# A change to a kernel

A Trainium2 kernel in raw Bass. Each change is traced through the code before it is run; then its result is given, and at the end why.

## The inputs

From the reference program:

~~~python
kernel_name = 'mk_decoder_preln_d1_seqx_r4_38fb36'
~~~

The reference program's inputs, by name, type and shape:

~~~text
x: float32 [8, 256, 256]
ctx_1024: float32 [8, 256, 256]
L0_attn_WA: float32 [256, 256]
L0_attn_WB: float32 [256, 256]
L0_attn_WAf: float32 [256, 256]
L0_attn_WBf: float32 [256, 256]
L0_attn_w1: float32 [1, 256]
L0_attn_w2: float32 [1, 256]
L0_attn_b: float32 [1]
L0_attn_Wc: float32 [1, 256]
L0_xattn_Wq: float32 [256, 256]
L0_xattn_Wk: float32 [256, 256]
L0_xattn_Wv: float32 [256, 256]
L0_ffn_norm_scale: float32 [256]
L0_ffn_w_router: float32 [8, 256]
L0_ffn_w_up: float32 [8, 1408, 256]
L0_ffn_w_down: float32 [8, 256, 704]
~~~

## The kernel

This version passes the check below. Parts that the changes do not touch are left out, as marked.

~~~python
import concourse.bass as bass
from concourse import mybir
from contextlib import ExitStack
P = 128
NBATCH = 8
SEQ = 256
D = 256
NT = NBATCH * SEQ // P
NE = 8
H = 704
HA = 512
HB = H - HA
NH = 6
HLAST = H - (NH - 1) * P
NHS = 2 * NH - 1
UPC = 2 * 2 * H
DNC = NH * D
DNH = DNC // 2
EXP = UPC + DNC
UNIFORM, MIXED = 2 * NT, NE // 2
NSLOT = UNIFORM + MIXED
TAB = UNIFORM + 2 * MIXED + NE
# ... lines 23 to 32 left out
                  (("before", P), ("key", NT * NE), ("restart", P), ("steps", P), ("tileno", 40 * NE),
                   ("column", P), ("starts", NSLOT), ("tokno", 2 * NT), ("padrow", 1))):
# ... lines 35 to 40 left out
def build(nc, x, ctxT, wproj, wproj2, w1, w2, gbias, wq, wk, wv, nscale, wr, wup, wdn, consts, consts_b, consts2, xrow_hbm, out):
    fp32, fp16, bf16, i32 = mybir.dt.float32, mybir.dt.float16, mybir.dt.bfloat16, mybir.dt.int32
    ALU, ACT, AX = mybir.AluOpType, mybir.ActivationFunctionType, mybir.AxisListType
    ds = bass.ds
    (at_const, n_const), (at_const_b, n_const_b), (at_route, n_route) = const_layout()
    ctx = ExitStack()
    with ctx:
        def sb(name, shape, dt=fp32):
            return ctx.enter_context(nc.sbuf_tensor(name, shape, dt))
        def sem(name):
            return ctx.enter_context(nc.semaphore(name))
        expert_w = sb("expert_w", [P, (NE + 1) * EXP])
        split_w = expert_w[:, :].bitcast(fp16)
# ... lines 54 to 59 left out
        cst_b = sb("cst_b", [P, n_const_b])
        front = sb("front", [P, 2 * W1 + 3 * 512 + 2 + 2 * NE + 1])
# ... lines 62 to 68 left out
        arena = sb("arena", [P, 8104])
        def view(base, lo, *shape):
            n = 1
            for s in shape:
                n *= s
            v = base[:, lo:lo + n]
            if len(shape) == 2:
                v = v.rearrange("p (a b) -> p a b", a=shape[0])
            if len(shape) == 3:
                v = v.rearrange("p (a b c) -> p a b c", a=shape[0], b=shape[1])
            return v
# ... lines 80 to 85 left out
        ident = const("ident")
# ... lines 87 to 98 left out
        inv_fro, dn_scale = inverse[:, 0:NE], inverse[:, NE:2 * NE]
        up_scale, h_scale, y_scale, descale, descale2 = (view(scales, NE * n, NE * w) for n, w in ((7, 2), (9, 1), (10, 1), (11, 1), (12, 1)))
# ... lines 101 to 103 left out
        def route(name):
            lo, hi = at_route[name]
            return cst2[:, lo:hi]
# ... lines 107 to 155 left out
        before16, ones16 = (view(arena, 128 * 13 + 64 * n, P // 2).bitcast(fp16) for n in range(2))
        vec = 128 * 14
        m1, km1, m2, km2, esum, rsum = (view(arena, vec + NT * n, NT) for n in range(6))
        posf = view(arena, vec + 8 * NT, 2 * NT)
# ... lines 160 to 166 stand in the diff
        entry = view(arena, o, 8)
        first_key, first_expert = view(arena, o + 8, 2).bitcast(i32), view(arena, o + 10, 2).bitcast(i32)
        token, past_uniform, past_all = (mix_descale[:, n:n + 1] for n in range(3))
        o += 16
        place = view(arena, o, 2 * TAB)
        o += 2 * TAB
# ... lines 173 to 176 left out
        in_tile = view(arena, o, NT * NSLOT).bitcast(fp16).rearrange("p (a n) -> p a n", n=NSLOT)
        o += NT * NSLOT
        in_col = view(arena, o, NT * P).bitcast(fp16).rearrange("p (a n) -> p a n", n=P)
        empty = view(arena, 7700, NSLOT)
        minus_tok, distance = view(arena, 7740, 2 * NT), view(arena, 7772, P)
# ... lines 182 to 190 stand in the diff
        xsT = view(arena, 1120, 2, 2 * P).bitcast(fp16).rearrange("p s (c n) -> p s c n", c=4)
        sg = view(arena, 1728, H)
        hh = view(arena, 2432, H)
        hT = view(arena, 3136, H).bitcast(fp16).rearrange("p (c n) -> p c n", c=NHS)
        yt = view(arena, 3904, 2, D)
        hs = view(arena, 4416, H).bitcast(fp16)
        hs_high, hs_low_tail, hs_low4, hs_low = hs[:, 0:H], hs[:, H:H + HLAST], hs[:, H + HLAST:H + HLAST + P], hs[:, 2 * H - HA:2 * H]
        pair_scale = view(arena, 5120, NSLOT)
        same_row = view(arena, 5840 + 2 * TAB + UPC // 2, MIXED, P)
        row_diag, y_mixed = view(squares_f, 0, MIXED, P), view(squares_f, MIXED * P, D)
        bank = [ctx.enter_context(nc.psum_tensor(f"bank{i}", [P, 512], fp32)) for i in range(8)]
        s_cst = sem("constants_loaded")
        s_fw = sem("front_weights_loaded")
        s_gns, s_ones = sem("gate_bias_and_norm_scale_loaded"), sem("ones_and_last_loaded")
# ... lines 205 to 212 stand in the diff
        s_sq, s_fro, s_scl = sem("squares_summed"), sem("norms_ready"), sem("weight_scale_step")
# ... lines 214 to 218 left out
        s_hi, s_lo = sem("weights_high_ready"), sem("weights_low_ready")
# ... lines 220 to 251 left out
        s_rc = sem("routing_constants_copied")
        s_ex = sem("exponents_ready")
        s_cnt = sem("counts_ready")
        s_prob, s_te = sem("probabilities_ready"), sem("tile_experts_ready")
# ... lines 256 to 262 left out
        s_up = sem("up_part_ready")
# ... lines 264 to 266 left out
        s_y, s_yt = sem("y_ready"), sem("y_copied")
# ... lines 268 to 277 left out
        def steps(eng, step, n, lo, hi):
            for t in range(lo):
                step(t // 2, t % 2, t)
            if hi > lo:
                with eng.Fori(lo // 2, hi // 2) as it:
                    step(it, 0, lo)
                    step(it, 1, lo + 1)
            for t in range(hi, n):
                step(t // 2, t % 2, t)
        def raw_up(region, c):
            at_c = region * EXP + c * 2 * H
            return expert_w[:, at_c:at_c + 2 * H]
# ... lines 290 to 305 stand in the diff
            return 16 * n
        def dn_at(c, low):
# ... lines 308 to 320 stand in the diff
        B_STEPS = (NBATCH + 4, 4, 8)
        @block.sync
        def _(sp):
            def load_x(b):
                sp.dma_start(rows[:, 2 * b:2 * b + 2, :], x[b].rearrange("(j p) n -> p j n", p=P)).then_inc(s_x[b], 16)
            load_x(0)
            first = at_const["ones"][0]
            sp.dma_start(cst[:, 0:first], consts[:, 0:first]).then_inc(s_cst, 16)
            for dst, src in ((w1_s, w1.partition_broadcast(P)), (w2_s, w2.partition_broadcast(P))):
                sp.dma_start(dst, src).then_inc(s_fw, 16)
            sp.dma_start(cst[:, first:n_const], consts[:, first:n_const]).then_inc(s_ones, 16)
            def load_up(e):
                sp.dma_start(expert_w[:, (e + 1) * EXP:(e + 1) * EXP + UPC], wup[e]).then_inc(s_upw[e], 16)
# ... lines 334 to 345 left out
            def load_down(e):
                dst, tail = raw_dn(e + 1), (NH - 1) * D
# ... lines 348 to 357 left out
            def step_b(it, k, r):
                if 2 <= r < NBATCH:
                    b, _, slot = at(it, k, 0)
                    sp.wait_ge(s_V, b - 1)
                    load_ctx(b, slot)
                    load_down(r)
                if r == NBATCH:
                    sp.wait_ge(s_V, NBATCH)
                    sp.dma_start(cst2, consts2).then_inc(s_cst2, 16)
                if live(r, 3, NBATCH):
                    b, _, _ = at(it, k, 3)
                    sp.wait_ge(s_xl, b + 1)
                    sp.dma_start(xrow_hbm[ds(b * SEQ, SEQ), 0:D].rearrange("(j p) n -> p j n", p=P),
                                 xrow_f[b % 2].rearrange("p (j n) -> p j n", j=2)).then_inc(s_row[b % 2], 16)
                    sp.wait_ge(s_x2s, b + 1)
                    sp.dma_start(out[ds(b * SEQ, SEQ), :].rearrange("(j p) n -> p j n", p=P), rows[:, ds(b * 2, 2), :]).then_inc(s_out0, 16)
            steps(sp, step_b, B_STEPS[0], B_STEPS[0], B_STEPS[0])
            sp.wait_ge(s_prob, 1)
# ... lines 376 to 418 stand in the diff
                            copy_half_up(q, c)
                    if HALF_DOWN_AFTER[q] == i:
                        copy_half_down(q)
            sp.wait_ge(s_add, added(NSLOT))
        @block.scalar
        def _(act):
            for dst, src in ((wb_s[:, :, 0:D], wproj), (wbf_s[:, :, 0:D], wproj2)):
                act.dma_start(dst, src).then_inc(s_fw, 16)
            act.wait_ge(s_cst, 16)
            nc.scalar.activation(spare[:, 1:2], const("mhalf")[:, 0:1], ACT.Sigmoid)
            nc.scalar.activation(ident16[:, :], ident, ACT.Copy).then_inc(s_sc, 1)
            def up_square(n, order):
                act.wait_ge(s_upw[n // 2], 16)
                if order:
                    act.wait_ge(s_sq, order)
# ... lines 434 to 440 left out
            def step_a(it, k, r):
                if r == 2:
                    act.wait_ge(s_gns, 32)
                if live(r, 1, NBATCH):
                    b, _, slot = at(it, k, 1)
# ... lines 446 to 456 left out
                if live(r, 1, NBATCH):
                    b, _, slot = at(it, k, 1)
# ... lines 459 to 464 left out
                if live(r, 2, NBATCH):
                    b, _, slot = at(it, k, 2)
# ... lines 467 to 483 left out
            def step_b(it, k, r):
                if live(r, 0, NBATCH):
                    b, _, _ = at(it, k, 0)
# ... lines 487 to 493 left out
                if live(r, 1, NBATCH):
                    b, _, slot = at(it, k, 1)
# ... lines 496 to 502 left out
                if live(r, 0, NBATCH):
                    b, _, _ = at(it, k, 0)
# ... lines 505 to 509 left out
                if live(r, 3, NBATCH):
                    b, _, slot = at(it, k, 3)
# ... lines 512 to 519 left out
                    nc.scalar.activation(xnT, bank[1][:, :].rearrange("p (c n) -> p c n", c=2),
                                         ACT.Copy).then_inc(s_xnT, 1)
# ... lines 522 to 525 left out
                    for j in range(2):
                        row = rows[:, ds(b * 2 + j, 1), :].squeeze(1)
                        last = nc.scalar.activation(row, row, ACT.Identity, bias=nb3[:, slot, j:j + 1],
                                                    scale=ve3[:, slot, 0, j:j + 1])
# ... lines 530 to 534 left out
                    down_square(r, NE + 2 * r + 1)
            steps(act, step_b, B_STEPS[0], B_STEPS[0], B_STEPS[0])
# ... lines 537 to 558 stand in the diff
            for slot in range(2):
                act.wait_ge(s_row[slot], 16 * NBATCH // 2)
            for n in range(DVE_COLS, 2 * NT):
# ... lines 562 to 564 left out
                nc.scalar.activation(distance, column, ACT.Abs, bias=slot_col[:, n:n + 1], scale=-1.0).then_inc(s_dist, 1)
                act.wait_ge(s_dist, m + 1)
                nc.scalar.activation(in_col[:, n], distance, ACT.Relu, bias=route("tokno")[:, n:n + 1],
                                     scale=minus_tok[:, n:n + 1]).then_inc(s_acol, 1)
            act.wait_ge(s_first_e, 1)
# ... lines 570 to 576 stand in the diff
            act.wait_ge(s_first, 1)
            nc.scalar.activation(xsT[:, 0], hT_bank[0][:, 0:4], ACT.Copy).then_inc(s_xsT[0], 16)
            act.wait_ge(s_te, 1)
            def step_e(it, k, r):
# ... lines 581 to 583 left out
                if live(r, 3, NSLOT):
                    j = i - 2
                    act.wait_ge(s_y, j + 1)
# ... lines 587 to 589 left out
                    if mixed(j):
                        nc.scalar.activation(y_mixed, bank[6 + j % 2][:, 0:D], ACT.Copy, scale=pair_scale[:, j:j + 1]).then_inc(s_ym, 1)
                    else:
                        nc.scalar.activation(yt[:, j % 2], bank[6 + j % 2][:, 0:D], ACT.Copy,
                                             scale=pair_scale[:, j:j + 1]).then_inc(s_yt, 1)
                if live(r, 1, NSLOT):
# ... lines 596 to 604 left out
                    nc.scalar.activation(sg[:, 0:HA], bank[0][:, 0:HA], ACT.Silu, scale=gate_scale).then_inc(s_sg, 1)
                if live(r, 2, NSLOT):
                    act.wait_ge(s_trh, i)
                    if r >= 3:
                        act.wait_ge(s_y, i - 1)
                    nc.scalar.activation(hT[:, 8:NHS], hT_bank[1], ACT.Copy).then_inc(s_hTb, 1)
                if live(r, 3, NSLOT) and mixed(j):
                    act.wait_ge(s_merged, ORDER[j] - UNIFORM + 1)
# ... lines 613 to 623 stand in the diff
                        act.wait_ge(s_h, 2 * i)
                    nc.scalar.activation(sg[:, HA:H], bank[2][:, 0:HB], ACT.Silu, scale=tail_scale).then_inc(s_sg, 1)
                if live(r, 1, NSLOT):
                    act.wait_ge(s_h, 2 * i + 1)
                    nc.scalar.activation(hs_high[:, 0:HA], hh[:, 0:HA], ACT.Copy).then_inc(s_hhi, 1)
# ... lines 629 to 635 stand in the diff
            pool.memset(uT[:, :, 0:1], 0.0)
            pool.memset(uT[:, :, SEQ:SEQ + 1], 0.0).then_inc(s_zero, 1)
# ... lines 638 to 642 left out
            def step_a(it, k, r):
                if live(r, 0, NBATCH):
                    b, _, slot = at(it, k, 0)
# ... lines 646 to 653 left out
                if live(r, 1, NBATCH):
                    b, _, slot = at(it, k, 1)
# ... lines 656 to 659 left out
                if r >= NBATCH:
                    m, lo, hi = r - NBATCH, (0, NT - 4, NT - 2)[r - NBATCH], (NT - 4, NT - 2, NT)[r - NBATCH]
# ... lines 662 to 668 left out
            def step_b(it, k, r):
# ... lines 670 to 672 left out
                if live(r, 1, NBATCH):
                    b, _, slot = at(it, k, 1)
# ... lines 675 to 679 left out
                if live(r, 3, NBATCH) and r != NBATCH + 2:
                    b, _, slot = at(it, k, 3)
                    pool.wait_ge(s_xh, b + 1)
                    nc.gpsimd.tensor_tensor(xrow[slot][:, :, D:2 * D], xn, xrow[slot][:, :, 0:D], ALU.subtract).then_inc(s_xl, 1)
                if live(r, 2, NBATCH):
                    b, _, slot = at(it, k, 2)
# ... lines 686 to 728 left out
        def _(dve):
# ... lines 730 to 734 left out
            def step_a(it, k, r):
# ... lines 736 to 751 left out
                if r == 0:
                    dve.wait_ge(s_fw, 64)
                    for n, (w, ww) in enumerate(((wb_s, w1_s), (wbf_s, w2_s))):
                        for c in range(2):
                            last = V.tensor_tensor_reduce(out=bank[6 + n][:, c * D:(c + 1) * D], in0=w[:, c, 0:D], in1=ww,
                                                          scale=1.0, scalar=0.0, op0=ALU.mult, op1=ALU.add, accum_out=w[:, c, D:D + 1])
# ... lines 758 to 764 left out
                if live(r, 3, NBATCH):
                    b, _, slot = at(it, k, 3)
# ... lines 767 to 784 left out
                if live(r, 1, NBATCH):
                    b, _, slot = at(it, k, 1)
# ... lines 787 to 799 left out
            dve.wait_ge(s_fwb, 64)
# ... lines 801 to 815 stand in the diff
                dve.wait_ge(s_O, NBATCH)
                V.tensor_scalar(column, route("column"), -1.0, None, ALU.mult).then_inc(s_rc, 1)
                V.tensor_copy(before16, route("before")).then_inc(s_rc, 1)
# ... lines 819 to 824 stand in the diff
                V.tensor_tensor_scan(count, const("ones"), const("ones"), -1.0, ALU.mult, ALU.add).then_inc(s_ent, 1)
                dve.wait_ge(s_ent, 1)
                V.tensor_tensor(number, count, ident, ALU.mult).then_inc(s_ent, 1)
                dve.wait_ge(s_ent, 2)
                V.tensor_reduce(token, number, AX.X, ALU.add).then_inc(s_ent, 1)
                dve.wait_ge(s_ent, 3)
                V.tensor_scalar(past_uniform, token, float(UNIFORM + MIXED), None, ALU.is_ge).then_inc(s_ent, 1)
                V.tensor_scalar(past_all, token, float(UNIFORM + 2 * MIXED), 1000.0, ALU.is_ge, ALU.mult).then_inc(s_ent, 1)
                V.tensor_scalar(entry_rank, token, -float(UNIFORM + 2 * MIXED), 0.0, ALU.add, ALU.max).then_inc(s_ent, 1)
                V.tensor_scalar(upper, token, float(P // 2), None, ALU.is_ge).then_inc(s_ent, 1)
                V.tensor_scalar(pad_row, token, float(PADROW), None, ALU.add).then_inc(s_ent, 1)
                dve.wait_ge(s_ent, 8)
                V.scalar_tensor_tensor(out=entry_slot, in0=past_uniform, scalar=-float(MIXED), in1=token, op0=ALU.mult, op1=ALU.add).then_inc(s_ent, 1)
                dve.wait_ge(s_ent, 9)
                V.tensor_tensor(entry_slot, entry_slot, past_all, ALU.subtract).then_inc(s_ent, 1)
# ... lines 840 to 858 left out
            def rotate(it, k, r, n, ready, rotated, read, dst, cos, sin):
                b, _, slot = at(it, k, 1)
                src = bank[2 + n][:, :].rearrange("p (m n) -> p m n", m=2)
# ... lines 862 to 870 left out
            def retention(it, k, r):
                b, _, _ = at(it, k, 2)
# ... lines 873 to 876 left out
            def step_b(it, k, r):
# ... lines 878 to 891 left out
                if live(r, 3, NBATCH):
                    b, _, slot = at(it, k, 3)
# ... lines 894 to 905 left out
                if live(r, 2, NBATCH):
                    b, _, slot = at(it, k, 2)
# ... lines 908 to 928 left out
            def link(ins):
                done[0] += 1
                ins.then_inc(s_rd, 1)
                dve.wait_ge(s_rd, done[0])
# ... lines 933 to 939 stand in the diff
            link(V.scalar_tensor_tensor(out=key1, in0=dsc, scalar=0.0, in1=key, op0=ALU.is_ge, op1=ALU.mult))
            link(V.tensor_reduce(km1, key1, AX.X, ALU.max))
            link(V.tensor_tensor(hot[:, 0], key1, wide(km1), ALU.is_equal))
            link(V.scalar_tensor_tensor(out=s2, in0=hot[:, 0], scalar=-1e30, in1=dsc, op0=ALU.mult, op1=ALU.add))
            link(V.tensor_reduce(m2, s2, AX.X, ALU.max))
            link(V.tensor_tensor(key2, s2, wide(m2), ALU.is_equal))
# ... lines 946 to 962 left out
            link(V.scalar_tensor_tensor(out=order, in0=whole, scalar=float(NE) / P, in1=route("key")[:, 0:NE], op0=ALU.mult, op1=ALU.add))
# ... lines 964 to 989 left out
            for n in range(DVE_COLS):
                V.tensor_scalar(in_col[:, n], column, slot_col[:, n:n + 1], route("tokno")[:, n:n + 1],
                                ALU.is_equal, ALU.mult).then_inc(s_col32, 1)
            link(V.tensor_reduce(entry[:, 0:1], order, AX.X, ALU.max))
            link(V.tensor_scalar(first_key[:, 0:1], entry[:, 0:1], -1.0, None, ALU.add))
# ... lines 995 to 997 left out
            V.tensor_scalar(take_idx[:, :], table, -1.0, 0.0, ALU.add, ALU.max).then_inc(s_take, 1)
# ... lines 999 to 1016 stand in the diff
            def scale_pairs(i):
                dve.wait_ge(s_xs[i % 2], 16 * (i // 2) + 16)
                if not mixed(i):
                    e = load_expert(slot_expert, ORDER[i])
                    V.tensor_tensor(pair_scale[:, i:i + 1], xs_row[:, i % 2, ds(e + D, 1)], y_scale[:, ds(e, 1)],
# ... lines 1022 to 1024 left out
                for m in range(2):
                    e = load_expert(slot_expert, ORDER[i] + m * MIXED)
                    part = slice(m * P // 2, (m + 1) * P // 2)
                    last = V.tensor_tensor(pair_scale[part, i:i + 1], xs_row[part, i % 2, ds(e + D, 1)], mix_y[part, q:q + 1], ALU.mult)
                last.then_inc(s_ps, 1)
            dve.wait_ge(s_first_e, 1)
# ... lines 1031 to 1037 stand in the diff
                i = r - 1
                if live(r, 2, NSLOT):
                    dve.wait_ge(s_trh, i)
                    if r >= 3:
                        dve.wait_ge(s_y, i - 1)
                    V.tensor_copy(hT[:, 0:8], hT_bank[0]).then_inc(s_hTa, 1)
                if live(r, 1, NSLOT):
# ... lines 1045 to 1048 left out
                    for q, (src, cols) in enumerate(((bank[1][:, 0:HA], slice(0, HA)), (bank[2][:, HB:2 * HB], slice(HA, H)))):
                        dve.wait_ge(s_sg, 2 * i + q + 1)
                        dve.wait_ge(s_up, 3 * i + q + 2)
# ... lines 1052 to 1055 left out
                if live(r, 1, NSLOT):
                    dve.wait_ge(s_hhi, 2 * i + 1)
                    V.tensor_tensor(hs_low, hh[:, 0:HA], hs_high[:, 0:HA], ALU.subtract).then_inc(s_hlo, 1)
                    dve.wait_ge(s_hhi, 2 * i + 2)
                    V.tensor_tensor(hs_low4, hh[:, HA:HA + P], hs_high[:, HA:HA + P], ALU.subtract)
                    V.tensor_tensor(hs_low_tail, hh[:, HA + P:H], hs_high[:, HA + P:H], ALU.subtract).then_inc(s_hlo, 1)
                if live(r, 0, NSLOT) and r > 0:
# ... lines 1063 to 1074 stand in the diff
                        e = load_expert(slot_expert, UNIFORM + m * MIXED + q)
                        part = slice(m * P // 2, (m + 1) * P // 2)
# ... lines 1077 to 1088 stand in the diff
                    V.tensor_scalar(to_pad, half_rows, -1.0, pad_row, ALU.mult, ALU.add).then_inc(s_half, 1)
                    dve.wait_ge(s_half, 4)
                    V.tensor_reduce(twice, same_row, AX.X, ALU.add).then_inc(s_half, 1)
# ... lines 1092 to 1099 left out
        def _(pe):
            T = nc.tensor
# ... lines 1102 to 1112 left out
            def project(slot, j):
                dst = bank[2 + 2 * slot + j][:, 0:W1]
# ... lines 1115 to 1122 left out
            def step_a(it, k, r):
                if live(r, 2, NBATCH):
                    b, _, slot = at(it, k, 2)
# ... lines 1126 to 1132 left out
                if live(r, 1, NBATCH):
                    b, _, slot = at(it, k, 1)
# ... lines 1135 to 1140 left out
                if live(r, 2, NBATCH):
                    _, _, slot = at(it, k, 2)
# ... lines 1143 to 1174 left out
            def step_b(it, k, r):
# ... lines 1176 to 1191 left out
                if live(r, 1, NBATCH):
                    b, _, slot = at(it, k, 1)
# ... lines 1194 to 1212 left out
                if live(r, 0, NBATCH):
                    b, _, _ = at(it, k, 0)
# ... lines 1215 to 1218 left out
                if live(r, 2, NBATCH):
                    b, _, slot = at(it, k, 2)
# ... lines 1221 to 1226 left out
                    T.matmul(bank[6][:, D:2 * D], retT[:, SEQ:SEQ + P], vt[:, slot, 1], start=False, stop=True).then_inc(s_O, 1)
                if live(r, 3, NBATCH):
                    b, _, _ = at(it, k, 3)
# ... lines 1230 to 1236 left out
                if r == NBATCH:
                    pe.wait_ge(s_sq, 3 * NE)
# ... lines 1239 to 1245 stand in the diff
            T.matmul(bank[0][:, 0:NE], before16, of_partition, start=True, stop=True).then_inc(s_cnt, 1)
# ... lines 1247 to 1258 left out
            T.matmul(bank[6][:, 0:2 * TAB], const("ones"), place, start=True, stop=True).then_inc(s_place, 1)
            keep_clock(1)
            pe.wait_ge(s_xs[0], 16)
            for c in range(4):
                last = T.transpose(hT_bank[0][:, c], xs[:, 0, c * P:(c + 1) * P], ident16[:, :])
            last.then_inc(s_first, 1)
            pe.wait_ge(s_te, 1)
# ... lines 1266 to 1272 stand in the diff
                        between()
                    if w and not c and lows:
                        pe.wait_ge(s_lo, lows)
                    flags = dict(start=m == 0, stop=m == len(products) - 1)
                    x = xsT[:, i % 2, 2 * a + c]
# ... lines 1278 to 1284 stand in the diff
            def down(j, home):
                y = bank[6 + j % 2][:, 0:D]
                pairs = [(c, c, w) for c in range(NH - 1) for w in range(2)]
                pairs += [(NH if c == NH - 2 else NH + 1 + c, c, 0) for c in range(NH - 1)] + [(NH - 1, NH - 1, 0), (NH - 1, NH - 1, 1)]
                pairs.sort(key=lambda v: v[1])
                for m, (block, c, w) in enumerate(pairs):
                    flags = dict(start=m == 0, stop=m == len(pairs) - 1)
                    h = hT[:, block]
# ... lines 1293 to 1299 stand in the diff
            home = {}
            def load_next_home(i):
                home[i] = load_home(i)
            load_next_home(0)
            def step_e(it, k, r):
                i = r - 1
                if live(r, 1, NSLOT):
                    lows = None
                    if i in FIRST_SLOT:
                        n = FIRST_SLOT.index(i)
                        pe.wait_ge(s_hi, 2 * n + 2)
                        lows = 2 * n + 4 if n else 2
                    if mixed(i):
                        pe.wait_ge(s_hup[ORDER[i] - UNIFORM], 32)
# ... lines 1314 to 1326 left out
                if live(r, 3, NSLOT) and mixed(i - 2):
                    q = ORDER[i - 2] - UNIFORM
                    pe.wait_ge(s_ym, q + 1)
                    if q == 0:
                        pe.wait_ge(s_half, 3)
# ... lines 1332 to 1338 stand in the diff
                    up(i, home[i], 1, HA, HA, 4 if i == 0 else None, (lambda: load_next_home(r)) if r < NSLOT else None)
                    if r >= 2:
                        pe.wait_ge(s_h, 2 * i)
                    up(i, home[i], 2, 2 * HA, 2 * HB)
                if live(r, 2, NSLOT):
                    j = i - 1
                    if j in FIRST_SLOT:
                        pe.wait_ge(s_dlo, 2 * FIRST_SLOT.index(j) + 2)
                    if mixed(j):
                        pe.wait_ge(s_hdn[ORDER[j] - UNIFORM], 16)
# ... lines 1349 to 1354 left out
def constants():
# ... lines 1356 to 1358 left out
    def put(arr, at, name, v):
        lo, hi = at[name]
# ... lines 1361 to 1370 left out
    scale = base[:, None] ** (u[None] / np.float32(512.0))
# ... lines 1372 to 1380 left out
    put(b, at2, "key", np.tile(NE - np.arange(NE), NT)[None])
# ... lines 1382 to 1401 left out
    cst, cst_b, cst2 = constants()
# ... lines 1403 to 1431 left out
~~~

## The check

Each version is built for the chip and then run in the instruction-level simulator with its race detector on. The run must end, and the outputs must be finite and agree with the reference within bounds. A version can fail by a data race, a semaphore race, a deadlock, NaN or inf, wrong values, a read of memory that it has not written, or a refusal by the build. The simulator fills memory that was never written with NaN and refuses most reads of bytes that still belong to an earlier tile.

## Change 1, to the kernel above

~~~diff
--- before.py
+++ after.py
@@ -160,7 +160,7 @@
         slot_at, slot_col = view(arena, vec + 18 * NT, 2 * NT), view(arena, vec + 6 * NT, 2 * NT)
         column = view(arena, vec + 12 * NT, 64).bitcast(fp16)
         o = vec + 20 * NT
-        (whole, order, odd, before_tail, half_no, tail, last_row, half_key, rank, expert_no) = (view(arena, o + NE * n, NE) for n in range(10))
+        (whole, order, odd, before_tail, half_no, tail, last_row, half_key, rank, expert_no, next_rank, expert_region) = (view(arena, o + NE * n, NE) for n in range(12))
         o += 12 * NE
         ahead, found = view(arena, o, 2, NE, NE), view(arena, o + 2 * NE * NE, 2, NE)
         o += 2 * NE * NE + 2 * NE
@@ -182,9 +182,8 @@
         assert o + NT * P <= 7700
         slot_expert = view(arena, 5840, TAB).bitcast(i32)[0:1]
         slot_home = view(arena, 5840 + TAB, TAB).bitcast(i32)[0:1]
-        half_up = [[split_w[:, NE * 2 * EXP + c * UPC:NE * 2 * EXP + (c + 1) * UPC] for c in range(2)],
-                   [cst_b[:, 0:UPC // 2].bitcast(fp16), view(arena, 5840 + 2 * TAB, UPC // 2).bitcast(fp16)]]
-        half_dn = [split_w[:, NE * 2 * EXP + 2 * UPC:NE * 2 * EXP + 2 * UPC + 2 * DNC], front[:, 0:DNC].bitcast(fp16)]
+        half_up = [cst_b[:, 0:UPC // 2].bitcast(fp16), view(arena, 5840 + 2 * TAB, UPC // 2).bitcast(fp16)]
+        half_dn = front[:, 0:DNC].bitcast(fp16)
         assert 5840 + 2 * TAB + UPC // 2 + MIXED * P <= 8104 and MIXED * P + D <= DNC // 2
         xs_row = view(arena, 0, 2, XROW)
         xs = view(arena, 0, 2 * XROW).bitcast(fp16).rearrange("p (s n) -> p s n", s=2)
@@ -205,8 +204,6 @@
         s_fwb, s_cstb = sem("stage_b_weights_loaded"), sem("stage_b_constants_loaded")
         s_upw = [sem(f"up_weights_loaded_{e}") for e in range(NE)]
         s_dnw = [sem(f"down_weights_loaded_{e}") for e in range(NE)]
-        s_fup = [[sem(f"up_weights_fetched_{k}_{c}") for c in range(2)] for k in range(2)]
-        s_fdn = [sem(f"down_weights_fetched_{k}") for k in range(2)]
         s_hup = [sem(f"half_up_weights_copied_{q}") for q in range(MIXED)]
         s_hdn = [sem(f"half_down_weights_copied_{q}") for q in range(MIXED)]
         s_dhi, s_dlo = sem("down_high_ready"), sem("down_low_ready")
@@ -290,16 +287,16 @@
         def raw_dn(region, h=None):
             at_h = region * EXP + UPC
             return expert_w[:, at_h:at_h + DNC] if h is None else expert_w[:, at_h + h * DNH:at_h + (h + 1) * DNH]
-        def up_source(k, c, e):
-            return raw_up(k + 1, c) if k else expert_w[:, ds(e * EXP + (EXP + c * 2 * H), 2 * H)]
-        def dn_source(k, h, e):
-            return raw_dn(k + 1, h) if k else expert_w[:, ds(e * EXP + (EXP + UPC + h * DNH), DNH)]
-        def up_part(k, c, low):
-            at_c = k * 2 * EXP + c * UPC + low * 2 * H
-            return split_w[:, at_c:at_c + 2 * H]
-        def dn_part(k, h, low):
-            at_h = k * 2 * EXP + 2 * UPC + h * DNC + low * DNH
-            return split_w[:, at_h:at_h + DNH]
+        def up_source(c, e, lo=0, n=2 * H):
+            return expert_w[:, ds(e * EXP + (EXP + c * 2 * H + lo), n)]
+        def dn_source(h, e):
+            return expert_w[:, ds(e * EXP + (EXP + UPC + h * DNH), DNH)]
+        def up_part(c, low, home, lo=0, n=2 * H):
+            at_c = c * UPC + low * 2 * H + lo
+            return split_w[:, at_c:at_c + n] if home is None else split_w[:, ds(home + at_c, n)]
+        def dn_part(h, low, home):
+            at_h = 2 * UPC + h * DNC + low * DNH
+            return split_w[:, at_h:at_h + DNH] if home is None else split_w[:, ds(home + at_h, DNH)]
         def mixed(i):
             return ORDER[i] >= UNIFORM
         def added(n):
@@ -308,13 +305,15 @@
             return 2 * UPC + (c // 3) * DNC + low * DNH + (c % 3) * D
         MARK_LINKS, COL_LINKS, TILE_LINKS, TABLE_LINKS = 13, 32, 33, 48
         DVE_COLS = 2 * NT - 7
-        ORDER = list(range(UNIFORM - MIXED)) + [n for q in range(MIXED) for n in (UNIFORM + q, UNIFORM - MIXED + q)]
+        ORDER = list(range(UNIFORM))
+        for q in range(MIXED):
+            ORDER.insert(25 + 3 * q, UNIFORM + q)
         FIRST_SLOT = [0, 4, 7, 11, 14, 18, 21, 25]
         def split_step(r):
             return (r + 1) // 3, (r + 1) % 3
         SPLIT_STEPS = range(1, 3 * NE - 1)
-        MIX_STEP = 22
-        HALF_UP_AFTER, HALF_DOWN_AFTER = (23, 26, 30, 33), (25, 28, 32, 35)
+        MIX_STEP, SAME_STEP = 23, 24
+        HALF_UP_AFTER, HALF_DOWN_AFTER = (23, 27, 30, 33), (25, 29, 32, 35)
         TILE_STEP = 1.5 * 2.0 ** 23 * P
         XN_VAR, XN_EPS = (1.0 + 1e-6) / XSCALE ** 2, 1e-5 * 1e-6 / XSCALE ** 2
         A_STEPS = (NBATCH + 3, 4, 8)
@@ -376,43 +375,25 @@
             sp.dma_start(xrow_hbm[:, D:XROW].rearrange("(j p) n -> p j n", p=P), ex).then_inc(s_probs, 16)
             def table_entry(table, at_c, top):
                 return sp.snap(sp.value_load(table[0:1, at_c:at_c + 1], min_val=0, max_val=top))
-            def fetch_up(k, c):
-                sp.wait_ge(s_te, 1)
-                sp.wait_ge(s_lo, 4)
-                e = table_entry(slot_expert, UNIFORM + 2 * MIXED + k, NE - 1)
-                sp.dma_start(raw_up(k + 1, c), wup[ds(e, 1)].squeeze(0)[:, c * 2 * H:(c + 1) * 2 * H]).then_inc(s_fup[k % 2][c], 16)
-            def fetch_down(k):
-                sp.wait_ge(s_dlo, 2)
-                e = table_entry(slot_expert, UNIFORM + 2 * MIXED + k, NE - 1)
-                dst, src, tail = raw_dn(k + 1), wdn[ds(e, 1)].squeeze(0), (NH - 1) * D
-                sp.dma_start(dst[:, 0:tail], src[:, 0:tail]).then_inc(s_fdn[k % 2], 16)
-                for lo in (0, HLAST):
-                    sp.dma_start(dst[lo:lo + HLAST, tail:DNC], src[0:HLAST, tail:DNC]).then_inc(s_fdn[k % 2], 16)
             def copy_half_up(q, c):
-                if q < 2:
+                if q == 0:
                     sp.wait_ge(s_lo, 2 * NE + 2)
                 else:
-                    sp.wait_ge(s_up, 3 * ORDER.index(UNIFORM + q - 2) + 3)
-                home = table_entry(slot_home, UNIFORM + MIXED + q, (NE - 1) * 2 * EXP)
-                sp.dma_start(half_up[q % 2][c], split_w[:, ds(home + c * UPC, UPC)]).then_inc(s_hup[q], 16)
+                    sp.wait_ge(s_up, 3 * ORDER.index(UNIFORM + q - 1) + 3)
+                home = table_entry(slot_home, UNIFORM + MIXED + q, NE * 2 * EXP)
+                sp.dma_start(half_up[c], split_w[:, ds(home + c * UPC, UPC)]).then_inc(s_hup[q], 16)
             def copy_half_down(q):
-                if q < 2:
+                if q == 0:
                     sp.wait_ge(s_dlo, 2 * NE)
                 else:
-                    sp.wait_ge(s_y, ORDER.index(UNIFORM + q - 2) + 1)
-                home = table_entry(slot_home, UNIFORM + MIXED + q, (NE - 1) * 2 * EXP)
-                sp.dma_start(half_dn[q % 2], split_w[:, ds(home + 2 * UPC, 2 * DNC)]).then_inc(s_hdn[q], 16)
+                    sp.wait_ge(s_y, ORDER.index(UNIFORM + q - 1) + 1)
+                home = table_entry(slot_home, UNIFORM + MIXED + q, NE * 2 * EXP)
+                sp.dma_start(half_dn, split_w[:, ds(home + 2 * UPC, 2 * DNC)]).then_inc(s_hdn[q], 16)
             for i in range(1, NSLOT):
                 sp.wait_ge(s_xs[i % 2], 16 * (i // 2) + 16)
                 if i >= 2:
                     sp.wait_ge(s_up, 3 * i - 3)
                 sp.dma_start_transpose(xsT[:, i % 2], xs[:, i % 2, 0:4 * P]).then_inc(s_xsT[i % 2], 16)
-                if i <= 3 * (NE - 1):
-                    n, part = (i + 2) // 3, (i + 2) % 3
-                    if part < 2:
-                        fetch_up(n, part)
-                    else:
-                        fetch_down(n)
                 for q in range(MIXED):
                     for c in range(2):
                         if HALF_UP_AFTER[q] + c == i:
@@ -537,22 +518,21 @@
             act.wait_ge(s_rd, 2)
             nc.scalar.activation(ex, dsc, ACT.Exp).then_inc(s_ex, 1)
             nc.scalar.activation(spare[:, 1:2], const("mhalf")[:, 0:1], ACT.Silu)
-            def up_high(k, c, e):
+            def up_high(k, c, e, home):
                 if k:
                     act.wait_ge(s_lo, 2 * k + 2)
-                    act.wait_ge(s_fup[k % 2][c], 16 * ((k + 1) // 2))
                 else:
                     act.wait_ge(s_out0, 16 * NBATCH)
-                nc.scalar.activation(up_part(k, c, 0), up_source(k, c, e), ACT.Copy, scale=up_scale[:, ds(e * 2 + c, 1)]).then_inc(s_hi, 1)
-            def down_high(k, h, e):
+                nc.scalar.activation(up_part(c, 0, home), up_source(c, e), ACT.Copy, scale=up_scale[:, ds(e * 2 + c, 1)]).then_inc(s_hi, 1)
+            def down_high(k, h, e, home):
                 if k:
                     act.wait_ge(s_dlo, 2 * k)
-                    act.wait_ge(s_fdn[k % 2], 48 * ((k + 1) // 2))
-                nc.scalar.activation(dn_part(k, h, 0), dn_source(k, h, e), ACT.Copy, scale=dn_scale[:, ds(e, 1)]).then_inc(s_dhi, 1)
+                nc.scalar.activation(dn_part(h, 0, home), dn_source(h, e), ACT.Copy, scale=dn_scale[:, ds(e, 1)]).then_inc(s_dhi, 1)
             def load_expert(table, at_c):
                 return act.snap(act.value_load(table[0:1, at_c:at_c + 1], min_val=0, max_val=NE - 1))
             def ranked(k):
-                return load_expert(slot_expert, UNIFORM + 2 * MIXED + k)
+                at_k = UNIFORM + 2 * MIXED + k
+                return load_expert(slot_expert, at_k), act.snap(act.value_load(slot_home[0:1, at_k:at_k + 1], min_val=0, max_val=NE * 2 * EXP))
             act.wait_ge(s_rd, COL_LINKS)
             act.wait_ge(s_xl, NBATCH)
             act.wait_ge(s_rtr, NBATCH)
@@ -570,7 +550,7 @@
             act.wait_ge(s_scl, 9)
             first = load_expert(first_expert, 0)
             for c in range(2):
-                up_high(0, c, first)
+                up_high(0, c, first, None)
             act.wait_ge(s_place, 1)
             nc.scalar.activation(slot_expert, bank[6][0:1, 0:TAB], ACT.Copy)
             nc.scalar.activation(slot_home, bank[6][0:1, TAB:2 * TAB], ACT.Copy).then_inc(s_te, 1)
@@ -613,11 +593,11 @@
                     nc.scalar.activation(yt[:, j % 2], bank[3][:, 0:D], ACT.Copy).then_inc(s_yt, 1)
                 if r in SPLIT_STEPS:
                     n, part = split_step(r)
-                    split = ranked(n) if n else first
+                    split = ranked(n) if n else (first, None)
                     if part < 2:
-                        up_high(n, part, split)
+                        up_high(n, part, *split)
                     else:
-                        down_high(n, 0, split)
+                        down_high(n, 0, *split)
                 if live(r, 1, NSLOT):
                     act.wait_ge(s_up, 3 * i + 3)
                     if r >= 2:
@@ -629,7 +609,7 @@
                     act.wait_ge(s_h, 2 * i + 2)
                     nc.scalar.activation(hs_high[:, HA:H], hh[:, HA:H], ACT.Copy).then_inc(s_hhi, 1)
                 if r in SPLIT_STEPS and part == 2:
-                    down_high(n, 1, split)
+                    down_high(n, 1, *split)
             steps(act, step_e, NSLOT + 3, NSLOT + 3, NSLOT + 3)
         @block.gpsimd
         def _(pool):
@@ -801,15 +781,15 @@
             for c in range(2):
                 V.tensor_scalar(wr_s[:, c], wr_s[:, c], ns_s[:, c:c + 1], 1.0 / XSCALE, ALU.mult, ALU.mult).then_inc(s_wr, 1)
             dve.wait_ge(s_cstb, 16)
-            def up_low(k, c, e, lo=0, n=2 * H):
+            def up_low(k, c, e, home, lo=0, n=2 * H):
                 dve.wait_ge(s_hi, 2 * k + c + 1)
-                V.scalar_tensor_tensor(out=up_part(k, c, 1)[:, lo:lo + n], in0=up_source(k, c, e)[:, lo:lo + n],
-                                       scalar=up_scale[:, ds(e * 2 + c, 1)], in1=up_part(k, c, 0)[:, lo:lo + n],
+                V.scalar_tensor_tensor(out=up_part(c, 1, home, lo, n), in0=up_source(c, e, lo, n),
+                                       scalar=up_scale[:, ds(e * 2 + c, 1)], in1=up_part(c, 0, home, lo, n),
                                        op0=ALU.mult, op1=ALU.subtract).then_inc(s_lo, 1)
-            def down_low(k, h, e):
+            def down_low(k, h, e, home):
                 dve.wait_ge(s_dhi, 2 * k + h + 1)
-                V.scalar_tensor_tensor(out=dn_part(k, h, 1), in0=dn_source(k, h, e), scalar=dn_scale[:, ds(e, 1)],
-                                       in1=dn_part(k, h, 0), op0=ALU.mult, op1=ALU.subtract).then_inc(s_dlo, 1)
+                V.scalar_tensor_tensor(out=dn_part(h, 1, home), in0=dn_source(h, e), scalar=dn_scale[:, ds(e, 1)],
+                                       in1=dn_part(h, 0, home), op0=ALU.mult, op1=ALU.subtract).then_inc(s_dlo, 1)
             def routing_constants():
                 dve.wait_ge(s_cst2, 16)
                 dve.wait_ge(s_ones, 16)
@@ -819,6 +799,7 @@
                 V.tensor_copy(ones16, const("ones")).then_inc(s_rc, 1)
                 V.tensor_scalar(minus_tok, route("tokno"), -1.0, None, ALU.mult).then_inc(s_rc, 1)
                 V.tensor_scalar(expert_no, route("key")[:, 0:NE], -1.0, float(NE), ALU.mult, ALU.add).then_inc(s_rc, 1)
+                V.tensor_scalar(expert_region, route("key")[:, 0:NE], -1.0, float(NE + 1), ALU.mult, ALU.add).then_inc(s_rc, 1)
                 V.tensor_scalar(slot_mark, route("starts"), TILE_STEP, None, ALU.add).then_inc(s_rc, 1)
             def entry_constants():
                 count, number = bank[7][:, 0:P], bank[7][:, P:2 * P]
@@ -933,7 +914,7 @@
             def wide(v):
                 return v.unsqueeze(2).broadcast_to([P, NT, NE])
             key = route("key").rearrange("p (j e) -> p j e", j=NT)
-            dve.wait_ge(s_rc, 6)
+            dve.wait_ge(s_rc, 7)
             dve.wait_ge(s_sc, NBATCH + 1)
             link(V.tensor_reduce(m1, sc[:, :, :], AX.X, ALU.max))
             link(V.tensor_tensor(dsc, sc[:, :, :], wide(m1), ALU.subtract))
@@ -999,18 +980,19 @@
             link(V.tensor_scalar(empty, table, 0.0, route("padrow"), ALU.is_equal, ALU.mult))
             V.scalar_tensor_tensor(out=add_idx[:, :], in0=table, scalar=-1.0, in1=empty,
                                    op0=ALU.add, op1=ALU.add).then_inc(s_take, 1)
-            link(V.tensor_reduce(rank, ahead[:, 0], AX.X, ALU.add))
-            link(V.tensor_scalar(rank, rank, -1.0, None, ALU.add))
+            link(V.tensor_reduce(next_rank, ahead[:, 0], AX.X, ALU.add))
+            link(V.tensor_scalar(rank, next_rank, -1.0, None, ALU.add))
             link(V.tensor_scalar(found[:, 0], last_row, entry_slot, None, ALU.is_le))
             link(V.scalar_tensor_tensor(out=half_key, in0=half_no, scalar=-1.0, in1=odd, op0=ALU.add, op1=ALU.mult))
             link(V.scalar_tensor_tensor(out=found[:, 1], in0=half_key, scalar=entry_half, in1=rank, op0=ALU.is_equal, op1=ALU.mult))
             link(V.tensor_reduce(entry[:, 1:3], found, AX.X, ALU.add))
             link(V.scalar_tensor_tensor(out=entry[:, 3:4], in0=entry[:, 1:2], scalar=float(NE), in1=entry[:, 1:2], op0=ALU.is_lt, op1=ALU.mult))
             link(V.scalar_tensor_tensor(out=entry[:, 4:5], in0=entry[:, 2:3], scalar=entry_rank, in1=entry[:, 3:4], op0=ALU.add, op1=ALU.add))
+            V.scalar_tensor_tensor(out=found[:, 1], in0=next_rank, scalar=entry[:, 4:5], in1=expert_region, op0=ALU.is_equal, op1=ALU.mult)
             link(V.scalar_tensor_tensor(out=found[:, 0], in0=rank, scalar=entry[:, 4:5], in1=expert_no, op0=ALU.is_equal, op1=ALU.mult))
-            link(V.tensor_reduce(entry[:, 5:6], found[:, 0], AX.X, ALU.add))
+            link(V.tensor_reduce(entry[:, 5:7], found, AX.X, ALU.add))
             link(V.tensor_scalar(place[:, 0:TAB], ident[:, 0:TAB], entry[:, 5:6], None, ALU.mult))
-            link(V.tensor_scalar(place[:, TAB:2 * TAB], ident[:, 0:TAB], entry[:, 4:5], float(2 * EXP), ALU.mult, ALU.mult))
+            link(V.tensor_scalar(place[:, TAB:2 * TAB], ident[:, 0:TAB], entry[:, 6:7], float(2 * EXP), ALU.mult, ALU.mult))
             assert done[0] == TABLE_LINKS, done[0]
             def load_expert(table, at_c):
                 return dve.snap(dve.value_load(table[0:1, at_c:at_c + 1], min_val=0, max_val=NE - 1))
@@ -1031,7 +1013,7 @@
             first = load_expert(first_expert, 0)
             for lo, n in ((0, HA), (HA, 2 * H - HA)):
                 for c in range(2):
-                    up_low(0, c, first, lo, n)
+                    up_low(0, c, first, None, lo, n)
             dve.wait_ge(s_te, 1)
             expert = {0: scale_pairs(0)}
             def step_e(it, k, r):
@@ -1063,12 +1045,14 @@
                     expert[r] = scale_pairs(r)
                 if r in SPLIT_STEPS:
                     n, part = split_step(r)
-                    split = load_expert(slot_expert, UNIFORM + 2 * MIXED + n) if n else first
+                    at_n = UNIFORM + 2 * MIXED + n
+                    split = (load_expert(slot_expert, at_n), dve.snap(dve.value_load(slot_home[0:1, at_n:at_n + 1], min_val=0,
+                                                                                     max_val=NE * 2 * EXP))) if n else (first, None)
                     if part < 2:
-                        up_low(n, part, split)
+                        up_low(n, part, *split)
                     else:
                         for h in range(2):
-                            down_low(n, h, split)
+                            down_low(n, h, *split)
                 if MIX_STEP <= r < MIX_STEP + MIXED:
                     q = r - MIX_STEP
                     for m in range(2):
@@ -1077,12 +1061,12 @@
                         for dst, src in ((mix_descale, descale), (mix_h, h_scale), (mix_y, y_scale)):
                             last = V.tensor_copy(dst[part, q:q + 1], src[part, ds(e, 1)])
                     last.then_inc(s_mix, 1)
-                if r == MIX_STEP + MIXED:
+                if r == SAME_STEP - 1:
                     V.tensor_copy(half_rows, add_idx[:, UNIFORM:NSLOT]).then_inc(s_half, 1)
                     dve.wait_ge(s_half, 1)
                     V.tensor_tensor(row_diag, ident.unsqueeze(1).broadcast_to([P, MIXED, P]),
                                     half_rows.unsqueeze(2).broadcast_to([P, MIXED, P]), ALU.mult).then_inc(s_half, 1)
-                if r == MIX_STEP + MIXED + 2:
+                if r == SAME_STEP:
                     dve.wait_ge(s_same, 1)
                     V.tensor_tensor(same_row, bank[3][:, 0:MIXED * P].rearrange("p (q n) -> p q n", q=MIXED),
                                     half_rows.unsqueeze(2).broadcast_to([P, MIXED, P]), ALU.is_equal).then_inc(s_half, 1)
@@ -1239,7 +1223,7 @@
                     pe.wait_ge(s_rq, NBATCH)
                     T.matmul(bank[3][:, 0:3 * NE], const("ones"), sums, start=True, stop=True).then_inc(s_fro, 1)
             steps(pe, step_b, *B_STEPS)
-            pe.wait_ge(s_rc, 6)
+            pe.wait_ge(s_rc, 7)
             pe.wait_ge(s_rd, MARK_LINKS)
             of_partition = cum.rearrange("p (e j) -> p e j", e=NE)[:, :, NT - 1]
             T.matmul(bank[1][:, 0:NE], ones16, of_partition, start=True, stop=True)
@@ -1266,7 +1250,7 @@
             products = [(c, a, w) for w in range(2) for c in range(2) for a in range(2 - w)]
             half = P // 2
             def load_home(i):
-                return pe.snap(pe.value_load(slot_home[0:1, ORDER[i]:ORDER[i] + 1], min_val=0, max_val=(NE - 1) * 2 * EXP))
+                return pe.snap(pe.value_load(slot_home[0:1, ORDER[i]:ORDER[i] + 1], min_val=0, max_val=NE * 2 * EXP))
             def up(i, home, q, lo, n, lows=None, between=None):
                 for m, (c, a, w) in enumerate(products):
                     if m == 2 and between:
@@ -1278,7 +1262,7 @@
                     at_w = w * 2 * H + lo
                     if mixed(i):
                         T.matmul(bank[q][0:half, 0:n], x[:, 0:half], split_w[:, ds(home + (c * UPC + at_w), n)], **flags)
-                        last = T.matmul(bank[q][half:P, 0:n], x[:, half:P], half_up[(ORDER[i] - UNIFORM) % 2][c][:, at_w:at_w + n], **flags)
+                        last = T.matmul(bank[q][half:P, 0:n], x[:, half:P], half_up[c][:, at_w:at_w + n], **flags)
                     else:
                         last = T.matmul(bank[q][:, 0:n], x, split_w[:, ds(home + (c * UPC + at_w), n)], **flags)
                 last.then_inc(s_up, 1)
@@ -1293,7 +1277,7 @@
                     if mixed(j):
                         at_w = dn_at(c, w) - 2 * UPC
                         T.matmul(y[0:half], h[:, 0:half], split_w[:, ds(home + dn_at(c, w), D)], **flags)
-                        last = T.matmul(y[half:P], h[:, half:P], half_dn[(ORDER[j] - UNIFORM) % 2][:, at_w:at_w + D], **flags)
+                        last = T.matmul(y[half:P], h[:, half:P], half_dn[:, at_w:at_w + D], **flags)
                     else:
                         last = T.matmul(y, h, split_w[:, ds(home + dn_at(c, w), D)], **flags)
                 last.then_inc(s_y, 1)
@@ -1332,7 +1316,7 @@
                     else:
                         pe.wait_ge(s_yt, ORDER.index(UNIFORM + q - 1) + 1)
                     T.matmul(bank[3][:, 0:D], same_row[:, q], y_mixed, start=True, stop=True).then_inc(s_merged, 1)
-                if r == MIX_STEP + MIXED + 1:
+                if r == SAME_STEP:
                     pe.wait_ge(s_half, 2)
                     T.matmul(bank[3][:, 0:MIXED * P], const("ones"), row_diag.rearrange("p q n -> p (q n)"), start=True, stop=True).then_inc(s_same, 1)
                 if live(r, 1, NSLOT):
~~~

### Trace

1. The hunks, in order.
   - Arena: `next_rank` and `expert_region` are named inside the 12*NE block.
   - `half_up` and `half_dn` become single buffers, and region NE of `expert_w` no longer holds a half.
   - The semaphores `s_fup` and `s_fdn` go.
   - `up_source`, `dn_source`, `up_part` and `dn_part` take a run-time expert and home.
   - `ORDER`, `MIX_STEP`, `SAME_STEP` and `HALF_*_AFTER` change.
   - SP loses its refetches, and its half copies wait on the previous q.
   - ACT and DVE splits take a home.
   - `s_rc` goes from 6 to 7.
   - The table gains `entry[:, 6:7]` for homes.
   - `row_diag` and `same_row` move to steps 23 and 24.
   - PE uses the single halves and the larger `max_val`.

2. Sizes. H = 704, so UPC = 2816, DNC = 1536 and EXP = 4352. `expert_w` has 9*4352 = 39168 fp32 columns, or 78336 fp16. The largest home is 8*8704 = 69632. The furthest down part ends at 69632 + 5632 + 1536 + 768 + 768 = 78336, exactly the end. Source e = 7 is region 8, also inside.

3. New arena names. `o = vec + 20*NT` = 1792 + 320 = 2112. Twelve views of 8 end at 2208, which is where `o += 12 * NE` already put `ahead`. `expert_region` is written in `routing_constants`, and `next_rank` by its reduce before `rank` reads it. `sg` (1728 to 2432) covers them later, but the loop's ACT writes follow `s_te`, behind `s_place` and the finished table.

4. Is the home right? `key` is NE - e, so `expert_region` = NE + 1 - key = e + 1, the raw region of expert e. `next_rank` is rank + 1. For an entry of rank k, `found[:, 1]` therefore selects the expert of rank k-1, and home is that expert's region. For k = 0 nothing matches and home is 0, which agrees with `home is None`. A middle case: if rank 2 is expert 5, rank 3 is split into region 6, and `slot_home` says 6*8704 = 52224. Products are (e+1)*17*512 with at most 8 significant bits, so the column sum and conversion lose nothing.

5. Unlinked write of `found[:, 1]`. Its input `entry[:, 4:5]` was linked. The next instruction writes `found[:, 0]`, links, and only then does the reduce read both. ScalarE, VectorE and GpSimdE queues are strict FIFO per the Trainium skill's PSUM page, so the later increment on the same engine covers the earlier write. `hs_low4` followed by `hs_low_tail` has the same shape. The output `entry[:, 5:7]` fits a view of 8. The link count is unchanged: two reductions and scalars are renamed and one unlinked instruction is added, so 48 holds.

6. `s_rc`: column, before16, ones16, minus_tok, expert_no, expert_region and slot_mark make 7. Both printed waits ask for 7. That closes.

7. Does a split destroy raw weights still needed? Raw up part c occupies fp32 columns c*1408 to (c+1)*1408 of its region; the split's high and low of part c fill the same bytes. Rank 0 raises `s_lo` by 4, each later rank by 2. `up_high(k)` waits `s_lo` 2k+2: k = 1 asks 4, k = 4 asks 10, k = 7 asks 16, in each case all lows of rank k-1. Down waits `s_dlo` 2k, again all lows of rank k-1. DVE lows follow `s_hi` or `s_dhi`. Each region is overwritten once, after its own expert is split, and rank 0 goes to the free region 0.

8. Removed fetches took away `s_te`, `s_lo`, `s_dlo`, `s_fup` and `s_fdn` waits. Raw data now comes from the initial loads; `up_square` shows ACT waiting `s_upw`, while `down_square`'s waits are left out. The old rank 0 could be any expert, so all raw regions already had to survive to the first split. Old half slot 0 in region NE would have hit expert 7's raw region, and it is gone. SP's first `slot_home` load comes after `s_lo` 18, and DVE raises those last counts after `s_te`, so the table is ordered before SP reads it.

9. Order. The inserts at 25, 28, 31 and 34 put mixed slots there in a list of 36. `FIRST_SLOT` ends at 25, so slot 25 waits `s_hi` 16 and `lows` 18: all ranks split. Uniform slots 25 on move later, which is safe for the splits.

10. Can SP's half copies deadlock? For q = 0, at i = 23 and 24 SP waits `s_lo` 18, met in DVE step 21. At i = 25 `s_dlo` 16 is met in step 22. Slot 25's up needs `s_hup[0]` 32, already issued. For q = 1, i = 27 requires `s_up` 78, which is also the buffer's wait 3*25+3. The second part goes at 28 after `s_up` 81, needing slot 26 only; down at 29 waits `s_y` 26. For q = 2: up at 30 needs 87, down at 32 needs `s_y` 29. For q = 3: up at 33 needs 96, part 1 at 34 needs 99, down at 35 needs `s_y` 32. Each `s_up` and `s_y` count named here is raised by PE before it waits for that copy, so these counts close no cycle. The same waits order reuse of the single buffers after the previous mixed slot's PE reads.

11. Buffer overlap. `half_up[1]` runs from 5936 to 7344, just above `slot_home` (ending 5936) and just below `same_row` (7344 to 7856). `same_row` covers `empty`, `minus_tok` and `distance`, all consumed before the slot loop.

12. `SAME_STEP`. DVE at r = 23 brings `s_half` to 2; PE at r = 24 waits 2, writes `bank[3]` and raises `s_same`; DVE at r = 24 waits 1 and reads. PE's matmul does not depend on DVE's end of step 24. The first merge is at r = 28 (slot 25), waiting `s_half` 3, so the read of `bank[3]` is finished. `row_diag` is read by PE before slot 23's second up part, and the first `half_dn` copy follows `s_up` 72 of slot 23.

13. `MIX_STEP` 23. Columns q = 0..3 are written at r = 23..26. `scale_pairs(25)` runs at r = 25 and slot 25's gates at r = 26, needing q = 0. Slots 28, 31 and 34 need q = 1, 2, 3 later. Would a wait for all four at slot 25 stall? The lines consuming `s_mix` are left out, so this stays an open question; the printed production is early enough for each q separately.

14. Operands. Low splits now have run-time offsets on output, both inputs and the scalar. The Trainium skill does not say that run-time offsets have a count limit. Elements start even-byte aligned, and all inputs start at partition 0.

15. Weighing. No fault follows from the printed lines. The riskiest new access is a split written over raw weights of the previous rank, closed by `act.wait_ge(s_lo, 2 * k + 2)` and `act.wait_ge(s_dlo, 2 * k)`. The unseen `s_mix` waits are the main remaining doubt. The forecast is that the version will pass.

Verdict before the run: it passes the check (chance of passing: 77 in 100).

### Result

The version passed the check.

## Why change 1 passed

A near version deadlocked:

~~~text
DeadlockException: Deadlock detected!
simulate(): machine quiescent with 10 timeline(s) still parked — deadlock:
  Core 0: PE waits for DVE, DVE waits for PE.
  The program has branches, so an instruction said to be still to come may never run.
  Core 0: PE is stuck at I-13599 (Matmult, kernel.py:1318): half_indices_step (Sem139) is 2 and must be >= 3. DVE I-7130 (TensorTensor, kernel.py:1071) would add 1, but comes 18 instructions after I-7079, where DVE is stuck; 5 more instructions would add to it.
[cut]
~~~

From that version to this one:

~~~diff
--- before.py
+++ after.py
@@ -313,5 +313,5 @@
             return (r + 1) // 3, (r + 1) % 3
         SPLIT_STEPS = range(1, 3 * NE - 1)
-        MIX_STEP = 22
+        MIX_STEP, SAME_STEP = 23, 24
         HALF_UP_AFTER, HALF_DOWN_AFTER = (23, 27, 30, 33), (25, 29, 32, 35)
         TILE_STEP = 1.5 * 2.0 ** 23 * P
@@ -1062,10 +1062,10 @@
                             last = V.tensor_copy(dst[part, q:q + 1], src[part, ds(e, 1)])
                     last.then_inc(s_mix, 1)
-                if r == MIX_STEP + MIXED:
+                if r == SAME_STEP - 1:
                     V.tensor_copy(half_rows, add_idx[:, UNIFORM:NSLOT]).then_inc(s_half, 1)
                     dve.wait_ge(s_half, 1)
                     V.tensor_tensor(row_diag, ident.unsqueeze(1).broadcast_to([P, MIXED, P]),
                                     half_rows.unsqueeze(2).broadcast_to([P, MIXED, P]), ALU.mult).then_inc(s_half, 1)
-                if r == MIX_STEP + MIXED + 2:
+                if r == SAME_STEP:
                     dve.wait_ge(s_same, 1)
                     V.tensor_tensor(same_row, bank[3][:, 0:MIXED * P].rearrange("p (q n) -> p q n", q=MIXED),
@@ -1317,5 +1317,5 @@
                         pe.wait_ge(s_yt, ORDER.index(UNIFORM + q - 1) + 1)
                     T.matmul(bank[3][:, 0:D], same_row[:, q], y_mixed, start=True, stop=True).then_inc(s_merged, 1)
-                if r == MIX_STEP + MIXED + 1:
+                if r == SAME_STEP:
                     pe.wait_ge(s_half, 2)
                     T.matmul(bank[3][:, 0:MIXED * P], const("ones"), row_diag.rearrange("p q n -> p (q n)"), start=True, stop=True).then_inc(s_same, 1)
~~~

The tight place is the first merge. `ORDER` now puts mixed slot 25 where the earlier kernel had its first at slot 28, so PE merges at r = 28 instead of 31, after `pe.wait_ge(s_half, 3)`. The third increment is the `same_row` instruction.

In the near version `MIX_STEP` was 22: row_diag ran at r = 26, the PE product at 27, `same_row` at `r == MIX_STEP + MIXED + 2` = 28. In that step DVE first serves slot 27 with `dve.wait_ge(s_up, 3 * i + q + 2)`, 83 for q = 0. PE raises that count only in `up(i, home[i], 1, ...)`, issued after the merge. So each engine waits for the other. The message fits: `half_indices_step` 2 where 3 is needed, the TensorTensor 18 instructions past DVE's stop. It cuts off before DVE's wait, so s_up 83 is likely, not named.

`SAME_STEP = 24` puts row_diag at 23 and the product and `same_row` at 24, four steps before the merge. PE's product precedes slot 23's second up part, so `s_same` is reachable. In the kernel before the change the merge at r = 31 came three steps after 28. The deciding rule comes from the code: a wait must not need an instruction behind a wait of the partner which this engine meets only after its own wait.

On a chip. No chip run of this version is shown, and a pass in the simulator leaves that open.

The trace in hindsight. The forecast was right. Step 12 decided it: it set `same_row` at r = 24 against the first merge at r = 28, though it did not run the `s_up` cycle that a later placing makes.

Step 9 is false: "Uniform slots 25 on move later". Uniforms 30 and 31 stay at positions 33 and 35; only 25 to 29 move.

Step 11 is false: "`same_row` covers `empty`, `minus_tok` and `distance`". It ends at 7856 and `distance` runs 7772 to 7900, so 84 of its 128 columns are covered.

Step 7 is false in "Each region is overwritten once": rank k is split into the region of rank k-1, so the region of the last rank's expert is no rank's home and is never overwritten. The ordering it argues from `s_lo` and `s_dlo` stands.

Step 8 rests on left-out `down_square` waits, and step 12's buffer reuse on the unseen place of `squares_f`. The pass settles, for the simulator, step 13's `s_mix` doubt and step 14's run-time offsets.

To carry over. When work is moved earlier in a hand-scheduled slot loop, recompute the step of every one-off producer it waits on, and check that the producer does not sit behind a wait which the consumer's engine meets only after its own wait.
